# A change to a kernel

A Trainium2 kernel in Tile. Each change is traced through the code before it is run; then its result is given, and at the end why.

## The inputs

From the reference program:

~~~python
kernel_name = 'mk_adaln_ffn_d1_seqx_r2_9d275b'
~~~

The reference program's inputs, by name, type and shape:

~~~text
x: float32 [16, 512, 512]
fside_16xSxS_0: float32 [16, 512, 512]
cond_64: float32 [16, 64]
mask_BxS_bk0: bool [16, 512]
L0_cond_g_in: float32 [512]
L0_cond_null_attn_bias: float32 [16]
L0_cond_Wq: float32 [512, 1024]
L0_cond_Wkv: float32 [512, 128]
L0_cond_Wo: float32 [1024, 512]
L0_cond_g_out: float32 [512]
L0_ffn_norm_weight: float32 [512]
L0_ffn_router_weight: float32 [16, 512]
L0_ffn_router_bias: float32 [16]
L0_ffn_fc1_weight: float32 [16, 2048, 512]
L0_ffn_fc1_bias: float32 [16, 2048]
L0_ffn_fc2_weight: float32 [16, 512, 2048]
L0_ffn_fc2_bias: float32 [16, 512]
~~~

## The kernel

This version passes the check below. Parts that the changes do not touch are left out, as marked.

~~~python
from contextlib import ExitStack
import concourse.bass as bass
import concourse.tile as tile
from concourse import mybir
from concourse.masks import make_identity
from concourse._compat import with_exitstack
F32 = mybir.dt.float32
BF16 = mybir.dt.bfloat16
F16 = mybir.dt.float16
I32 = mybir.dt.int32
U8 = mybir.dt.uint8
AF = mybir.ActivationFunctionType
ALU = mybir.AluOpType
AX = mybir.AxisListType
PSUM = bass.MemoryType.PSUM
DRAM = bass.MemoryType.DRAM
P = 128
EPS = 1e-5
BIG = float(2.0**100)
@with_exitstack
def tile_adaln_ffn(
    ctx: ExitStack,
    tc: tile.TileContext,
    x: bass.AP,
    bias: bass.AP,
    null_kv: bass.AP,
    mask: bass.AP,
# ... lines 28 to 41 left out
):
    nc = tc.nc
    B, N, D = x.shape
    H = 2 * bias.shape[0]
    DH = null_kv.shape[1]
    E, _, F = fc1.shape
    NT = B * N
    TT = NT // P
    CAP = NT // E
    DC = D // P
    FC = F // P
    QB = N // P
    HP = H // 2
    NC = P // E
    CR = TT // NC
    G = CAP // P
    scale = DH ** -0.5
    assert 2 * DH == P and DC == QB == G == 4 and N == D == CAP == 512
    ext = [P * (q + 1) for q in range(QB)]
    off = [sum(ext[:q]) for q in range(QB)]
    SW = off[-1] + ext[-1]
    PB = 3 * (QB - 1) + QB
    toff = [sum(QB - k for k in range(kb)) for kb in range(QB)]
    TB = SW // P
    SQ = 32
    SN = P // SQ
    x_t = x.rearrange("b n d -> (b n) d")
    out_t = out.rearrange("b n d -> (b n) d")
    dram = ctx.enter_context(tc.tile_pool(name="dram", bufs=1, space=DRAM))
    table = dram.tile([NT, D], F32, name="table")
    gtab = dram.tile([NT, E], F32, name="gtab")
    ctab = dram.tile([E * TT, P], F32, name="ctab")
    causal = dram.tile([HP, P, 2, SW], F32, name="causal")
    keep = ctx.enter_context(tc.tile_pool(name="keep", bufs=1))
    ident = keep.tile([P, P], F32, name="ident")
    make_identity(nc, ident)
    lt = keep.tile([P, E, TT], F32, name="lt")
    ones = keep.tile([P, P], F32, name="ones")
    nc.vector.memset(ones, 1.0)
    same = keep.tile([P, P], F32, name="same")
    same_v = same.rearrange("p (e c) -> p e c", c=NC)
    nc.gpsimd.affine_select(
        out=same_v, in_=ones.rearrange("p (e c) -> p e c", c=NC), pattern=[[-NC, E], [0, NC]],
        compare_op=ALU.is_ge, fill=0.0, base=0, channel_multiplier=1,
    )
    nc.gpsimd.affine_select(
        out=same_v, in_=same_v, pattern=[[NC, E], [0, NC]],
        compare_op=ALU.is_ge, fill=0.0, base=NC - 1, channel_multiplier=-1,
    )
    ahead_of = keep.tile([P, P], F32, name="ahead_of")
    nc.gpsimd.affine_select(
        out=ahead_of, in_=same, pattern=[[1, P]], compare_op=ALU.is_ge, fill=0.0,
        base=-1, channel_multiplier=-1,
    )
    same16 = keep.tile([P, P], F16, name="same16")
    nc.vector.tensor_copy(same16, same)
    ahead16 = keep.tile([P, P], F16, name="ahead16")
    nc.vector.tensor_copy(ahead16, ahead_of)
    bits = keep.tile([P, 31], I32, name="bits")
    for k in range(31):
        nc.vector.memset(bits[:, k : k + 1], 1 << k)
    class Pinned:
        def __init__(self, engine):
            self.engine = engine
        def __getattr__(self, name):
            made = getattr(self.engine, name)
            return lambda *args, **kwargs: tc.keep_in_program_order(made(*args, **kwargs))
    te, ve, se, ge, sy = [
        Pinned(a) for a in (nc.tensor, nc.vector, nc.scalar, nc.gpsimd, nc.sync)
    ]
    with ExitStack() as st:
        const = st.enter_context(tc.tile_pool(name="const", bufs=1))
        work = st.enter_context(tc.tile_pool(name="work", bufs=2))
        xnp = st.enter_context(tc.tile_pool(name="xnp", bufs=QB))
        small = st.enter_context(tc.tile_pool(name="small", bufs=4))
        seq = st.enter_context(tc.tile_pool(name="seq", bufs=2))
        biasp = st.enter_context(tc.tile_pool(name="biasp", bufs=2))
        probs = st.enter_context(tc.tile_pool(name="probs", bufs=2))
        probd = st.enter_context(tc.tile_pool(name="probd", bufs=1))
        probt = st.enter_context(tc.tile_pool(name="probt", bufs=2))
        qap = st.enter_context(tc.tile_pool(name="qap", bufs=2))
        outp = st.enter_context(tc.tile_pool(name="outp", bufs=2 * HP - 2))
        ps_s = st.enter_context(tc.tile_pool(name="ps_s", bufs=4, space=PSUM))
        ps_t = st.enter_context(tc.tile_pool(name="ps_t", bufs=1, space=PSUM))
        ps_m = st.enter_context(tc.tile_pool(name="ps_m", bufs=3, space=PSUM))
        wkv_c = wkv.rearrange("(c p) n -> p c n", p=P)
        wvk_sb = const.tile([P, DC, 2 * DH], F32, name="wvk_sb")
        g_in_sb = const.tile([P, DC], F32, name="g_in_sb")
        wq_sb = const.tile([P, DC, H * DH], F32, name="wq_sb")
        nb_sb = const.tile([P, H], F32, name="nb_sb")
        nn_sb = const.tile([P, H], F32, name="nn_sb")
        vk_col = const.tile([P, 1], F32, name="vk_col")
        nv_col = const.tile([P, 1], F32, name="nv_col")
        wo_sb = const.tile([P, HP, D], F32, name="wo_sb")
        g_out_sb = const.tile([P, D], F32, name="g_out_sb")
        nw_sb = const.tile([P, D], F32, name="nw_sb")
        rw_sb = const.tile([P, DC, E], F32, name="rw_sb")
        rb_sb = const.tile([P, E], F32, name="rb_sb")
        x0 = {}
        for t in range(QB):
            x0[t] = work.tile([P, D], F32, name=f"x_0_{t}", tag="x" if t < 2 else "xf")
            nc.sync.dma_start(out=x0[t], in_=x_t[t * P : (t + 1) * P, :])
        for j in range(2):
            nc.scalar.dma_start(
# ... lines 146 to 161 left out
        def later_weights():
            ge.dma_start(out=wo_sb, in_=wo.rearrange("(c p) n -> p c n", p=P))
            ge.dma_start(out=g_out_sb, in_=g_out.partition_broadcast(P))
            ge.dma_start(out=nw_sb, in_=norm_w.partition_broadcast(P))
            ge.dma_start(out=rw_sb, in_=router_w.rearrange("(c p) e -> p c e", p=P))
            ge.dma_start(out=rb_sb, in_=router_b.partition_broadcast(P))
        mhalf = const.tile([P, 1], F32, name="mhalf")
        nc.vector.memset(mhalf, -0.5)
        one_sb = const.tile([P, P], BF16, name="one_sb")
# ... lines 171 to 174 left out
        for i in range(2):
            km = const.tile([P, N], BF16, name=f"km{i}")
            nc.vector.memset(km, 0.0)
            kms.append(km)
        class Norm:
            def __init__(self, tag):
                self.tag = tag
            def column(self, name, n=1):
                return small.tile([P, n], F32, name=f"{self.tag}_{name}", tag=f"{self.tag}_{name}")
            def inv_sqrt(self, src, mul):
                t = self.column("t")
                ve.tensor_scalar(t, src, mul, EPS, ALU.mult, ALU.add)
                r = self.column("r")
                ge.tensor_tensor(r, t, mhalf, ALU.pow)
                return r
            def measure(self, src):
                self.src = src
                s6 = self.column("s6", nc.vector.BN_STATS_DIM)
                ve.bn_stats(s6, src)
                self.mv = self.column("mv", nc.vector.BN_AGGR_DIM)
                ve.bn_aggr(self.mv, s6)
                self.r = self.inv_sqrt(self.mv[:, 1:2], 1.0)
            def apply(self, dst):
                ve.tensor_scalar(dst, self.src, self.mv[:, 0:1], self.r, ALU.subtract, ALU.mult)
        def load_bias(p):
            bt = biasp.tile([P, 2, SW], F32, name=f"bias_{p}", tag="bias")
            nc.sync.dma_start(out=bt, in_=causal[p % HP] if p >= HP else bias[p])
            return bt
        def mask_bias(p, bt):
            for q in range(QB):
                diag = bt[:, :, off[q] + ext[q] - P : off[q] + ext[q]]
                ge.affine_select(
                    out=diag, in_=diag, pattern=[[0, 2], [-1, P]],
                    compare_op=ALU.is_ge, fill=-BIG, base=0, channel_multiplier=1,
                )
            ge.dma_start(out=causal[p], in_=bt)
        class Sequence:
            def __init__(self, b):
                self.b = b
                self.xts, self.xns, self.ots, self.xfs, self.zs, self.zps = {}, {}, [], {}, {}, {}
            def load(self, t):
                b = self.b
                rows = slice(b * N + t * P, b * N + (t + 1) * P)
                xt = work.tile([P, D], F32, name=f"x_{b}_{t}", tag="x")
                nc.sync.dma_start(out=xt, in_=x_t[rows, :])
                self.xts[t] = xt
            def turn(self, t):
                if t == 0:
                    self.xnt = seq.tile([P, DC, N], F32, name=f"xnt_{self.b}", tag="xnt")
                odd = self.b == 0 and t % 2 == 1
                pool, tag = (ps_m, "m") if odd else (ps_t, "t")
                tp = pool.tile([P, DC, P], F32, name=f"xtp_{self.b}_{t}", tag=tag)
                for c in range(DC):
                    te.transpose(tp[:, c, :], self.xns[t][:, c * P : (c + 1) * P], ident)
                dst = self.xnt[:, :, t * P : (t + 1) * P]
                if odd:
                    for c in range(DC):
                        se.activation(dst[:, c, :], tp[:, c, :], AF.Copy, scale=g_in_sb[:, c : c + 1])
                else:
                    ve.tensor_tensor(
                        dst, tp, g_in_sb.unsqueeze(2).to_broadcast([P, DC, P]), ALU.mult
                    )
            def mask(self):
                m8 = small.tile([DH + 1, N], U8, name=f"m8_{self.b}", tag="m8", bufs=1)
                self.km = kms[self.b % 2]
                for r in (0, DH):
                    nc.sync.dma_start(out=m8[r : r + 1, :], in_=mask[self.b : self.b + 1, :])
                for r in (0, DH):
                    ve.tensor_scalar(
                        self.km[r : r + 1, :], m8[r : r + 1, :], BIG, -BIG, ALU.mult, ALU.add
                    )
            def keys_values(self, i):
                if i == 0:
                    self.ka = seq.tile([P, N], F32, name=f"ka_{self.b}", tag="ka")
                    self.vt = seq.tile([DH, N], F32, name=f"vt_{self.b}", tag="vt")
                toks = slice(i * N // 2, (i + 1) * N // 2)
                kp = ps_m.tile([P, N // 2], F32, name=f"kp_{self.b}_{i}", tag="m")
                for c in range(DC):
                    te.matmul(
                        kp, wvk_sb[:, c, :], self.xnt[:, c, toks], start=(c == 0), stop=(c == DC - 1)
                    )
                se.activation(self.ka[DH:, toks], kp[DH:, :], AF.Identity, bias=vk_col[DH:, :])
                ve.tensor_scalar(self.vt[:, toks], kp[:DH, :], vk_col[:DH, :], None, ALU.add)
                nc.sync.dma_start(out=self.ka[:DH, toks], in_=self.ka[DH:, toks])
            def turn_values(self):
                tp = ps_t.tile([P, QB, DH], F32, name=f"vtp_{self.b}", tag="t")
                for t in range(QB):
                    te.transpose(tp[:, t, :], self.vt[:, t * P : (t + 1) * P], ident[:DH, :DH])
                self.vp = seq.tile([P, QB, DH], F32, name=f"vp_{self.b}", tag="vp")
                se.copy(self.vp, tp)
            def project(self, t, i):
                b = self.b
                if i == 0:
                    self.zs[t] = work.tile([P, D], F32, name=f"z_{b}_{t}", tag="z")
                cols = slice(i * D // 2, (i + 1) * D // 2)
                op = ps_m.tile([P, D // 2], F32, name=f"op_{b}_{t}_{i}", tag="m")
                for c in range(HP):
                    te.matmul(
                        op, self.ots[c][:, t * P : (t + 1) * P], wo_sb[:, c, cols],
                        start=(c == 0), stop=(c == HP - 1),
                    )
                    if c == HP // 2 - 1:
                        yield
                se.copy(self.zs[t][:, cols], op)
            def project_part(self, t, cs):
                b = self.b
                op = ps_m.tile([P, D], F32, name=f"opp_{b}_{t}_{cs[0]}", tag="m")
# ... lines 282 to 286 left out
                if cs[0] == 0:
                    self.zps[t] = xnp.tile([P, D], F32, name=f"zp_{b}_{t}", tag="xn")
                    se.copy(self.zps[t], op)
                else:
                    self.zs[t] = self.zps[t]
                    ve.tensor_tensor(self.zs[t], op, self.zps[t], ALU.add)
            def turn_router(self, t):
                b = self.b
                xf = self.xfs.pop(t)
                self.rp = ps_m.tile([P, DC, P], F32, name=f"xfp_{b}_{t}", tag="m")
                for c in range(DC):
                    te.transpose(self.rp[:, c, :], xf[:, c * P : (c + 1) * P], ident)
                self.xft = work.tile([P, DC, P], F32, name=f"xft_{b}_{t}", tag="xft")
                se.copy(self.xft, self.rp)
            def logits(self, t):
                lp = self.rp[:, 0, :E]
                for c in range(DC):
                    te.matmul(
                        lp, self.xft[:, c, :], rw_sb[:, c, :], start=(c == 0), stop=(c == DC - 1)
                    )
                ve.tensor_tensor(lt[:, :, self.b * QB + t], lp, rb_sb, ALU.add)
        class InNorm:
            def __init__(self, sq, t):
                self.sq, self.t, self.norm = sq, t, Norm("ln")
            def a(self):
                self.norm.measure(self.sq.xts.pop(self.t))
            def b(self):
                xn = xnp.tile([P, D], F32, name=f"xn_{self.sq.b}_{self.t}", tag="xn")
                self.norm.apply(xn)
                self.sq.xns[self.t] = xn
            def c(self):
                pass
            d = root = c
        class OutNorm:
            def __init__(self, sq, t):
                self.sq, self.t, self.norm = sq, t, Norm("lo")
            def a(self):
                self.z = self.sq.zs.pop(self.t)
                self.norm.measure(self.z)
            def b(self, tail=False):
                self.norm.apply(self.z)
                (ve if tail else ge).tensor_tensor(self.z, self.z, g_out_sb, ALU.mult)
            def c(self):
                sq, t = self.sq, self.t
                self.xf = work.tile([P, D], F32, name=f"xf_{sq.b}_{t}", tag="xf")
                self.ss = small.tile([P, 1], F32, name=f"ss_{sq.b}_{t}", tag="ss")
                se.activation(self.xf, self.z, AF.Square, accum_out=self.ss)
            def root(self):
                self.rr = Norm("rms").inv_sqrt(self.ss, 1.0 / D)
            def d(self):
                sq, t = self.sq, self.t
                ve.scalar_tensor_tensor(self.xf, self.z, self.rr, nw_sb, ALU.mult, ALU.mult)
                row = sq.b * N + t * P
                nc.sync.dma_start(out=table[row : row + P, :], in_=self.xf)
                sq.xfs[t] = self.xf
        class Pair:
            def __init__(self, sq, hp):
                self.sq, self.hp = sq, hp
                self.name = f"{sq.b}_{hp}"
                self.sps = {}
            def queries(self):
                qp = ps_m.tile([P, N], F32, name=f"qp_{self.name}", tag="m")
                for c in range(DC):
                    te.matmul(
                        qp, wq_sb[:, c, self.hp * P : (self.hp + 1) * P], self.sq.xnt[:, c, :],
                        start=(c == 0), stop=(c == DC - 1),
                    )
                    if c == DC // 2 - 1:
                        yield
                self.qa = qap.tile([P, N], F32, name=f"qa_{self.name}", tag="qa")
                se.activation(self.qa, qp, AF.Copy, scale=scale)
            def scores(self, *blocks):
                sq = self.sq
                sps = [
                    ps_s.tile([P, N], F32, name=f"sp_{self.name}_{j}_{blocks[0]}", tag="s")
# ... lines 362 to 365 left out
                for q in blocks:
                    w = ext[q]
                    for j in range(2):
                        te.matmul(
# ... lines 370 to 379 left out
            def reduce(self, q, bias_t):
                if q == QB - 1:
                    self.pt = probs.tile([P, 2, PB, P], F32, name=f"p_{self.name}", tag="p")
                    self.nm = small.tile([P, 2, QB], F32, name=f"nm_{self.name}", tag="nm")
                    self.sm = small.tile([P, 2, QB], F32, name=f"sm_{self.name}", tag="sm")
                def blocks(a):
                    return a.rearrange("p (k c) -> p k c", c=P)
                for j in range(2):
                    h = 2 * self.hp + j
                    ve.tensor_tensor_reduce(
                        out=self.row(j, q), in0=blocks(self.sps[q][j]),
                        in1=blocks(bias_t[:, j, off[q] : off[q] + ext[q]]),
                        scale=-1.0, scalar=nn_sb[:, h : h + 1], op0=ALU.add, op1=ALU.min,
                        accum_out=self.nm[:, j, q : q + 1],
                    )
            def row(self, j, q):
                return self.pt[:, j, q : q + 3 * q + 1 : 3, :]
            def exps(self, q):
                for j in range(2):
                    cols = self.row(j, q)
                    se.activation(
                        cols, cols, AF.Exp, bias=self.nm[:, j, q : q + 1], scale=-1.0,
                        accum_out=self.sm[:, j, q : q + 1],
                    )
            def sums(self):
                hp = self.hp
                ne = small.tile([P, 2, QB], F32, name=f"ne_{self.name}", tag="ne")
                ve.tensor_tensor(
                    ne, self.nm, nb_sb[:, 2 * hp : 2 * hp + 2].unsqueeze(2).to_broadcast([P, 2, QB]),
                    ALU.add,
                )
                se.activation(ne, ne, AF.Exp)
                ve.tensor_tensor(self.sm, self.sm, ne, ALU.add)
                self.rs = small.tile([P, 2, QB], F32, name=f"rs_{self.name}", tag="rs")
                ve.reciprocal(self.rs, self.sm)
            def normalize(self, *qs):
                for q in qs:
                    for j in range(2):
                        cols, r = self.row(j, q), self.rs[:, j, q : q + 1]
                        if q > 0:
                            se.activation(cols, cols, AF.Copy, scale=r)
                        else:
                            ve.tensor_scalar_mul(cols, cols, r)
            def turn(self):
                self.squares = probd.tile([P, SN, 2, TB, SQ], F32, name=f"sq_{self.name}", tag="sq")
                for at, to, n in ((0, 0, 7), (8, 7, 2), (12, 9, 1)):
                    for j in range(2):
                        ve.transpose(
                            self.squares[:, :, j, to : to + n, :].rearrange("p b n i -> p n b i"),
                            self.pt[:, j, at : at + n, :].rearrange("p n (b i) -> p n b i", i=SQ),
                        )
                self.ptt = probt.tile([P, SN, 2, TB, SQ], F32, name=f"pt_{self.name}", tag="pt")
            def move(self, engine, some):
                for i in some:
                    a, b = divmod(i, SN)
                    engine.dma_start(
                        out=self.ptt[b * SQ : (b + 1) * SQ, a],
                        in_=self.squares[a * SQ : (a + 1) * SQ, b],
                    )
            def turn_last(self):
                self.ptt = probt.tile([P, SN, 2, TB, SQ], F32, name=f"pt_{self.name}", tag="pt")
                for j in range(2):
                    for i, kbs in enumerate(((0,), (1,), (2, 3))):
                        todo = [(kb, q) for kb in kbs for q in range(kb, QB)]
                        pool, tag = ((ps_t, "t"), (ps_s, "s"))[i % 2]
                        tp = pool.tile([P, len(todo), P], F32, name=f"tp_{j}_{i}", tag=tag)
# ... lines 446 to 450 left out
                        if i % 2 == 0:
                            se.copy(dst, src)
                        else:
                            ve.tensor_copy(dst, src)
            def attend(self):
                ap = ps_m.tile([P, N], F32, name=f"ap_{self.name}", tag="m")
                for kb in range(QB):
                    for j in range(2):
                        te.matmul(
                            ap[j * DH : (j + 1) * DH, kb * P :], self.sq.vp[:, kb, :],
                            self.ptt[:, :, j, toff[kb] : toff[kb] + QB - kb, :].rearrange(
                                "p a n i -> p n a i"
                            ),
                            start=(kb == 0), stop=(kb == QB - 1),
                        )
                ot = outp.tile([P, N], F32, name=f"ot_{self.name}", tag="ot")
                se.activation(ot, ap, AF.Identity, bias=nv_col)
                self.sq.ots.append(ot)
        def steps(*parts):
            for part in parts:
                if hasattr(part, "__next__"):
                    yield from part
                else:
                    part()
                yield
        def some(todo, n=None):
            while n is None or n > 0:
                if next(todo, todo) is todo:
                    return
                n = None if n is None else n - 1
        seqs = {b: Sequence(b) for b in range(B)}
        end = B - 1
        halves, norms, routes, first, ins, loads = {}, {}, {}, {}, {}, {}
        early = HP - 3
        for b in range(B):
            at = b * HP
            if b:
                beside = (
                    {1: (0,), 2: (1,), 3: (2,), 4: (3,), 5: (4, 5), 6: (6,), 7: (7,)} if b < end
                    else {1: (0, 1), 2: (2, 3), 3: (4, 5), 4: (6, 7)}
                )
                for k, hs in beside.items():
                    halves[at + k] = [(b - 1, h) for h in hs]
                for t, k in enumerate((3, 5, 6, 8) if b < end else (2, 3, 4, 5)):
                    norms[at + k] = (b - 1, t)
                for t, k in enumerate((4, 6, 7, 10) if b < end else (3, 4, 5, 6)):
                    routes[at + k] = (b - 1, t)
            if b + 1 <= end:
                ts, ks, v = ((0, 1, 2, 3), (2, 4), 5) if b else ((1, 2, 3, 4), (3, 5), 6)
                for t, k in enumerate(ts):
                    first.setdefault(at + k, []).append(lambda b=b, t=t: seqs[b + 1].turn(t))
                for i, k in enumerate(ks):
                    first.setdefault(at + k, []).append(lambda b=b, i=i: seqs[b + 1].keys_values(i))
                first.setdefault(at + v, []).append(lambda b=b: seqs[b + 1].turn_values())
                first.setdefault(at + 4, []).append(lambda b=b: seqs[b + 1].mask())
            if b + 2 <= end:
                for t, k in enumerate((1, 2, 4, 7) if b else (4, 5, 6, 7)):
                    ins[at + k] = [(b + 2, t)]
        ins[0], ins[1] = [(1, 0), (1, 1)], [(1, 2), (1, 3)]
        for p, tiles in ins.items():
            loads.setdefault(max(p - 2, -1), []).extend(tiles)
        seqs[0].xts = x0
        biases = {0: load_bias(0)}
        for pair in ((0, 1), (2, 3)):
            begun = [InNorm(seqs[0], t) for t in pair]
            for n in begun:
                n.a()
            for n in begun:
                n.b()
        mask_bias(0, biases[0])
        ve.tensor_scalar_mul(vk_col, vk_col, -1.0)
        for t in range(QB):
            seqs[0].turn(t)
        ve.tensor_scalar_mul(nn_sb, nb_sb, -1.0)
        seqs[0].mask()
        for i in range(2):
            seqs[0].keys_values(i)
        seqs[0].turn_values()
        ahead = Pair(seqs[0], 0)
        some(ahead.queries())
        for b, t in loads.get(-1, ()):
            seqs[b].load(t)
        now, behind, turned, late = None, None, None, ()
        for p in range(B * HP + 1):
            b, hp = divmod(p, HP)
            now, ahead = ahead, None
            if p + 1 < B * HP:
                biases[p + 1] = load_bias(p + 1)
                ahead = Pair(seqs[(p + 1) // HP], (p + 1) % HP)
            for c, t in loads.get(p, ()):
                seqs[c].load(t)
            bt = biases.pop(p, None)
            chains = [InNorm(seqs[c], t) for c, t in ins.get(p, ())]
            if p in norms:
                chains.append(OutNorm(seqs[norms[p][0]], norms[p][1]))
            second = steps(*[seqs[c].project(*divmod(h, 2)) for c, h in halves.get(p, ())])
            asked = ahead.queries() if ahead else steps()
            if now:
                now.scores(3)
                now.scores(2, 0)
                now.reduce(3, bt)
                now.exps(3)
                now.reduce(2, bt)
                now.reduce(0, bt)
                now.exps(2)
                now.exps(0)
            for n in late:
                n.root()
            if now and behind:
                behind.turn()
                behind.move(sy, range(6, SN * SN))
                behind.move(ge, range(6))
            if p + 1 < HP:
                mask_bias(p + 1, biases[p + 1])
            if p == 1:
                later_weights()
            if 0 <= p - HP < NT // P:
                rows = slice((p - HP) * P, (p - HP + 1) * P)
                sy.dma_start(out=out_t[rows, :], in_=x_t[rows, :])
            for n in late:
                n.d()
            some(asked, 1)
            if now:
                now.scores(1)
            else:
                behind.turn_last()
            some(asked)
            if now:
                now.reduce(1, bt)
                now.exps(1)
            some(second, 1)
            if p in routes:
                seqs[routes[p][0]].turn_router(routes[p][1])
            for n in chains:
                n.a()
# ... lines 586 to 591 left out
            if now:
                now.normalize(0)
                now.normalize(3)
            for part in first.get(p, ()):
                part()
            if now:
                now.normalize(2, 1)
            some(second, 2)
            if p in routes:
                seqs[routes[p][0]].logits(routes[p][1])
            some(second)
            for n in chains:
                n.c()
            late = chains
            for t in {HP - 2: (0,), HP - 1: (1,), HP: (2, 3)}.get(p - end * HP, ()):
                seqs[end].project_part(t, range(early))
            if not now:
                behind.attend()
            turned, behind = behind, now
        last = seqs[end]
        ve, se, ge, sy = nc.vector, nc.scalar, nc.gpsimd, nc.sync
        for t in range(QB):
            last.project_part(t, range(early, HP))
            n = OutNorm(last, t)
            n.a()
            n.b(tail=True)
            n.c()
            n.root()
            n.d()
        for t in range(QB):
            last.turn_router(t)
            last.logits(t)
    wp1 = ctx.enter_context(tc.tile_pool(name="wp1", bufs=4))
    wp2 = ctx.enter_context(tc.tile_pool(name="wp2", bufs=4))
    w2t = ctx.enter_context(tc.tile_pool(name="w2t", bufs=1))
    rt = ctx.enter_context(tc.tile_pool(name="rt", bufs=1))
    FQ = 4
    FW = F // 2 // FQ
    def weights(e):
        w1, w2 = [], []
        for i in range(FQ):
            w = wp1.tile([P, DC, 2, FW], F32, name=f"w1_{e}_{i}", tag="w1")
            for h in range(2):
                at = h * F // 2 + i * FW
                nc.sync.dma_start(
                    out=w[:, :, h, :], in_=fc1[e, :, at : at + FW].rearrange("(c p) f -> p c f", p=P)
                )
            w1.append(w)
        for i in range(FQ):
            w = wp2.tile([P, 2, FW // P, D], F32, name=f"w2_{e}_{i}", tag="w2")
            for h in range(2):
                at = h * F // 2 + i * FW
                nc.sync.dma_start(
                    out=w[:, h], in_=fc2[e, at : at + FW, :].rearrange("(c p) d -> p c d", p=P)
                )
            w2.append(w)
        return w1, w2
    blk = rt.tile([P, E, G], F32, name="blk")
    ridx = rt.tile([P, E, G], I32, name="ridx")
    slot = rt.tile([P, G], F32, name="slot")
    nc.gpsimd.iota(slot, pattern=[[P, G]], base=0, channel_multiplier=1,
                   allow_small_or_imprecise_dtypes=True)
    e64 = rt.tile([P, E, G], F32, name="e64")
    nc.gpsimd.iota(e64, pattern=[[TT, E], [0, G]], base=0, channel_multiplier=0,
                   allow_small_or_imprecise_dtypes=True)
    b1_sb = rt.tile([P, E, FC], F32, name="b1_sb")
    nc.sync.dma_start(out=b1_sb, in_=fc1_b.rearrange("p (e c) -> p e c", e=E))
    sel = w2t.tile([P, CR, P], F32, name="sel", tag="t2")
    gate = w2t.tile([P, E, TT], F32, name="gate", tag="t3")
    first = weights(0)
    xg_p = ctx.enter_context(tc.tile_pool(name="xg_p", bufs=1))
    sp = ctx.enter_context(tc.tile_pool(name="sp", bufs=2))
    hid = ctx.enter_context(tc.tile_pool(name="hid", bufs=FC // 2))
    yp = ctx.enter_context(tc.tile_pool(name="yp", bufs=3))
    te, ve, ge = [Pinned(a) for a in (nc.tensor, nc.vector, nc.gpsimd)]
    def find(e):
        cg = sp.tile([P, G, P], F32, name=f"cg_{e}", tag="cg", bufs=1)
        for g in range(G):
            ge.indirect_dma_start(
                out=cg[:, g, :], out_offset=None, in_=ctab[:, :],
                in_offset=bass.IndirectOffsetOnAxis(ap=ridx[:, e, g : g + 1], axis=0),
            )
        return cg
    def locate(e, cg):
        ve.tensor_tensor(cg, cg, slot.unsqueeze(2).to_broadcast([P, G, P]), ALU.is_le)
        wi = sp.tile([P, G], F32, name=f"wi_{e}", tag="wi")
        ve.tensor_reduce(wi, cg, AX.X, ALU.add)
        tok = sp.tile([P, G], I32, name=f"tok_{e}", tag="tok", bufs=3)
        ve.scalar_tensor_tensor(tok, blk[:, e, :], float(P), wi, ALU.mult, ALU.add)
        return tok
    def fetch(e, tok):
        xg = xg_p.tile([P, G, D], F32, name=f"xg_{e}", tag="xg")
        for g in range(G):
            ge.indirect_dma_start(
                out=xg[:, g, :], out_offset=None, in_=table[:, :],
                in_offset=bass.IndirectOffsetOnAxis(ap=tok[:, g : g + 1], axis=0),
            )
        return xg
    HC, HD, HT = FC // 2, DC // 2, CAP // 2
    def weight_sums(e, i, w):
        a = [[w[:, k * HD : (k + 1) * HD, h] for k in range(2)] for h in range(2)]
        t = wp1.tile([P, 3, HD, FW], F32, name=f"ws_{e}_{i}", tag="ws", bufs=3)
        s1, (s2, s3, s4) = a[1][0], [t[:, n] for n in range(3)]
        return (a, (s1, s2, s3, s4)), [
            lambda: ve.tensor_tensor(s3, a[0][0], a[1][0], ALU.subtract),
            lambda: ve.tensor_tensor(s1, a[1][0], a[1][1], ALU.add),
            lambda: ve.tensor_tensor(s2, s1, a[0][0], ALU.subtract),
            lambda: ve.tensor_tensor(s4, a[0][1], s2, ALU.subtract),
        ]
    def each(todo):
        for part in todo:
            part()
    with ExitStack() as st:
        big = st.enter_context(tc.tile_pool(name="big", bufs=1))
        sm = st.enter_context(tc.tile_pool(name="sm", bufs=2))
        ps_c = st.enter_context(tc.tile_pool(name="ps_c", bufs=2, space=PSUM))
        ps_w = st.enter_context(tc.tile_pool(name="ps_w", bufs=2, space=PSUM))
        CN = CR * P
        l2 = big.tile([P, CR, P], F32, name="l2")
        lt_v = lt.rearrange("p e (c r) -> p (e c) r", r=CR)
        for i in range(CR // 4):
            tp = ps_w.tile([P, 4, P], F32, name=f"ltp_{i}", tag="w")
            for r in range(4):
                nc.tensor.transpose(tp[:, r, :], lt_v[:, :, 4 * i + r], ident)
            if i % 2 == 0:
                nc.scalar.copy(l2[:, 4 * i : 4 * i + 4, :], tp)
            else:
                nc.vector.tensor_copy(l2[:, 4 * i : 4 * i + 4, :], tp)
        l2 = l2.rearrange("p r i -> p (r i)")
        def count(flags, than, op, red):
            nc.vector.tensor_scalar(flags, l2, than, None, op, ALU.add, accum_out=red)
        gt = sel.rearrange("p r i -> p (r i)")
        cand = None
        for k in range(31, -1, -1):
            red = sm.tile([P, 1], F16, name=f"red_{k}", tag="red")
            count(gt, 0.0 if cand is None else cand.bitcast(F32), ALU.is_ge, red)
            cnt = ps_c.tile([P, 1], F32, name=f"cnt_{k}", tag="cnt")
            nc.tensor.matmul(cnt, same16, red, start=True, stop=True)
            nxt = sm.tile([P, 1], I32, name=f"cand_{k}", tag="cand", bufs=3)
# ... lines 731 to 733 left out
            else:
                if k > 0:
                    up = sm.tile([P, 1], I32, name=f"up_{k}", tag="up")
                    nc.vector.tensor_tensor(up, cand, bits[:, k - 1 : k], ALU.bitwise_xor)
                else:
                    up = cand
                back = sm.tile([P, 1], I32, name=f"back_{k}", tag="back")
# ... lines 741 to 746 left out
        eq = big.tile([P, CN], F32, name="eq")
        red2 = sm.tile([P, 2], F16, name="red2")
        count(gt, thr, ALU.is_gt, red2[:, 0:1])
        count(eq, thr, ALU.is_equal, red2[:, 1:2])
        offp = ps_c.tile([P, 3], F32, name="offp", tag="offp", bufs=1)
        nc.tensor.matmul(offp[:, 0:2], ahead16, red2, start=True, stop=True)
        nc.tensor.matmul(offp[:, 2:3], same16, red2[:, 0:1], start=True, stop=True)
        offs = sm.tile([P, 2], F32, name="offs")
        nc.vector.tensor_copy(offs, offp[:, 0:2])
        room = sm.tile([P, 1], F32, name="room")
# ... lines 757 to 760 left out
        s_eq = big.tile([P, CN], F32, name="s_eq")
        ve.tensor_tensor_scan(s_eq, one_v, eq, 0.0, ALU.mult, ALU.add)
        upto = big.tile([P, CR, P], F32, name="upto")
        upto_f = upto.rearrange("p r i -> p (r i)")
        ve.tensor_scalar(upto_f, s_eq, offs[:, 1:2], room, ALU.add, ALU.min)
        ve.scalar_tensor_tensor(upto_f, s_gt, offs[:, 0:1], upto_f, ALU.add, ALU.add)
        ctab_v = ctab.rearrange("(p r) i -> p (r i)", r=CR)
        nc.sync.dma_start(out=ctab_v[0:NC, :], in_=upto_f[0:NC, :])
        nc.scalar.dma_start(out=ctab_v[NC:, :], in_=upto_f[NC:, :])
        spread = l2.rearrange("p (i r) -> p i r", r=CR)
        def tile_ends(es):
            n = es.stop - es.start
            rows = slice(es.start * NC, es.stop * NC)
            ve.tensor_tensor(
                spread[:, rows, :], ident[:, rows].unsqueeze(2).to_broadcast([P, n * NC, CR]),
                upto[:, :, P - 1].unsqueeze(1).to_broadcast([P, n * NC, CR]), ALU.mult,
            )
            ends = ps_w.tile([P, n, TT], F32, name=f"ends_{es.start}", tag="w")
            te.matmul(
                ends, ones, spread[:, rows, :].rearrange("p (e c) r -> p e (c r)", c=NC),
                start=True, stop=True,
            )
            return ends
        def slot_tiles(e, ends):
            flags = hid.tile([P, G, TT], F32, name=f"flags_{e}", tag="h")
            ve.tensor_tensor(
                flags, ends.unsqueeze(1).to_broadcast([P, G, TT]),
                slot.unsqueeze(2).to_broadcast([P, G, TT]), ALU.is_le,
            )
            ve.tensor_reduce(blk[:, e, :], flags, AX.X, ALU.add)
            ve.tensor_tensor(ridx[:, e, :], blk[:, e, :], e64[:, e, :], ALU.add)
# ... lines 792 to 794 left out
        for es in (slice(1, E // 2), slice(E // 2, E)):
            ends = tile_ends(es)
            kept = yp.tile([P, es.stop - es.start, TT], F32, name=f"kept_{es.start}", tag="y")
# ... lines 798 to 811 left out
    xe_p = ctx.enter_context(tc.tile_pool(name="xe_p", bufs=1))
    up = ctx.enter_context(tc.tile_pool(name="up", bufs=1))
    hsp = ctx.enter_context(tc.tile_pool(name="hsp", bufs=FC // 4))
    ps_x = ctx.enter_context(tc.tile_pool(name="ps_x", bufs=1, space=PSUM))
    ps_a = ctx.enter_context(tc.tile_pool(name="ps_a", bufs=2, space=PSUM))
    ps_r = ctx.enter_context(tc.tile_pool(name="ps_r", bufs=3, space=PSUM))
    def other_slot_tiles(i):
        es, kept = groups[i]
        for g in range(G):
            flags = sp.tile([P, es.stop - es.start, TT], F32, name=f"flags_{i}_{g}", tag="cg", bufs=1)
            ve.tensor_scalar(flags, kept, slot[:, g : g + 1], None, ALU.is_le)
            ve.tensor_reduce(blk[:, es, g], flags, AX.X, ALU.add)
        ve.tensor_tensor(ridx[:, es, :], blk[:, es, :], e64[:, es, :], ALU.add)
    def over_e(a):
        return a.unsqueeze(1).to_broadcast([P, E, TT])
    def shares():
        top = sp.tile([P, TT], F32, name="top", bufs=1)
        ve.tensor_reduce(top, lt.rearrange("p e t -> p t e"), AX.X, ALU.max)
        ve.tensor_tensor(gate, lt, over_e(top), ALU.subtract)
        nc.scalar.activation(gate, gate, AF.Exp)
        yield
        gate_v = gate.rearrange("p e (c r) -> p r (e c)", r=CR)
        for i in range(CR // 4):
            tp = ps_x.tile([P, 4, P], F32, name=f"selp_{i}", tag="x")
# ... lines 836 to 840 left out
        gs = sp.tile([P, TT], F32, name="gs", bufs=1)
        ve.tensor_reduce(gs, gate.rearrange("p e t -> p t e"), AX.X, ALU.add)
        none = sp.tile([P, TT], F32, name="none", bufs=1)
# ... lines 844 to 846 left out
        share = w2t.tile([P, TT, E], F32, name="share", tag="t4")
        ve.tensor_tensor(share.rearrange("p t e -> p e t"), gate, over_e(gs), ALU.mult)
        ge.dma_start(out=gtab.rearrange("(t p) e -> p t e", p=P), in_=share)
        yield
    class Expert:
        def __init__(self, e, ws):
            self.e = e
            self.w1, self.w2 = ws
            self.sums, self.hs, self.hsums = {}, {}, {}
        def load_b2(self):
            self.b2 = sp.tile([P, D], F32, name=f"b2_{self.e}", tag="b2", bufs=1)
            nc.sync.dma_start(out=self.b2, in_=fc2_b[self.e].partition_broadcast(P))
        def turn(self, g):
            if g == 0:
                self.xe = xe_p.tile([P, DC, CAP], F32, name=f"xe_{self.e}", tag="xe")
            tp = ps_x.tile([P, DC, P], F32, name=f"xgp_{self.e}_{g}", tag="x")
            for c in range(DC):
                te.transpose(tp[:, c, :], self.xg[:, g, c * P : (c + 1) * P], ident)
            dst = self.xe[:, :, g * P : (g + 1) * P]
            if self.e == 0 and g % 2 == 1:
                nc.scalar.copy(dst, tp)
            else:
                ve.tensor_copy(dst, tp)
        def slot_sums(self):
            b = [[self.xe[:, i * HD : (i + 1) * HD, j * HT : (j + 1) * HT] for j in range(2)]
                 for i in range(2)]
            t = xe_p.tile([P, 3, HD, HT], F32, name=f"xt_{self.e}", tag="xt")
            t1, (t2, t3, t4) = b[0][1], [t[:, i] for i in range(3)]
            ve.tensor_tensor(t3, b[1][1], b[0][1], ALU.subtract)
            ve.tensor_tensor(t1, b[0][1], b[0][0], ALU.subtract)
            ve.tensor_tensor(t2, b[1][1], t1, ALU.subtract)
            ve.tensor_tensor(t4, b[1][0], t2, ALU.subtract)
            self.b, self.t = b, (t1, t2, t3, t4)
        def weight_sums(self, i):
            self.sums[i], todo = weight_sums(self.e, i, self.w1[i])
            return todo
        def first_layer(self, m, beside):
            a, (s1, s2, s3, s4) = self.sums[m]
            b, (t1, t2, t3, t4) = self.b, self.t
            name = f"{self.e}_{m}"
            def product(out, w, x, start=True):
                for r in range(2):
                    for c in range(HD):
                        te.matmul(
                            out[:, r, :], w[:, c, r * P : (r + 1) * P], x[:, c, :],
                            start=start and r == c == 0, stop=(c == HD - 1),
                            skip_group_check=not start or r > 0,
                        )
            def bank(pool, tag, of):
                return pool.tile([P, 2, HT], F32, name=f"{of}_{name}", tag=tag)
            def gelu(a, h, r):
                f = h * HC + 2 * m + r
                nc.scalar.activation(a[0], a[1], AF.Gelu, bias=b1_sb[:, self.e, f : f + 1])
            each(beside[0])
            pa, pb, pc = bank(ps_a, "pa", "pa"), bank(ps_r, "r", "pb"), bank(ps_a, "pc", "pc")
            product(pa, a[0][0], b[0][0])
            product(pb, s2, t2)
            u2 = up.tile([P, 2, HT], F32, name=f"u2_{name}", tag="u2")
# ... lines 905 to 910 left out
            u3 = up.tile([P, 2, HT], F32, name=f"u3_{name}", tag="u3")
            ve.tensor_tensor(u3, u2, pd, ALU.add)
            low, high = self.hs[m] = [
                hid.tile([P, 2, CAP], F32, name=f"h_{self.e}_{h}_{m}", tag="h") for h in range(2)
# ... lines 915 to 931 left out
        def hidden_sums(self, m):
            low, high = self.hs[m]
            a = [[h[:, :, j * HT : (j + 1) * HT] for h in (low, high)] for j in range(2)]
            t = hsp.tile([P, 3, 2, HT], F32, name=f"hs_{self.e}_{m}", tag="hs")
            s1, (s2, s3, s4) = a[1][0], [t[:, i] for i in range(3)]
            self.hsums[m] = a, (s1, s2, s3, s4)
            return [
                lambda: ve.tensor_tensor(s3, a[0][0], a[1][0], ALU.subtract),
                lambda: ve.tensor_tensor(s1, a[1][0], a[1][1], ALU.add),
                lambda: ve.tensor_tensor(s2, s1, a[0][0], ALU.subtract),
                lambda: ve.tensor_tensor(s4, a[0][1], s2, ALU.subtract),
            ]
        def second_sums(self, m):
            w = self.w2[m]
            b = [[w[:, h, :, j * D // 2 : (j + 1) * D // 2] for j in range(2)] for h in range(2)]
            if m == 0:
                self.t2 = [
                    w2t.tile([P, FQ, FW // P, D // 2], F32, name=f"w2t_{self.e}_{i}", tag=f"t{i}")
# ... lines 950 to 953 left out
            self.bs[m] = b, (t1, t2, t3, t4)
            return [
                lambda: ve.tensor_tensor(t3, b[1][1], b[0][1], ALU.subtract),
                lambda: ve.tensor_tensor(t1, b[0][1], b[0][0], ALU.subtract),
                lambda: ve.tensor_tensor(t2, b[1][1], t1, ALU.subtract),
                lambda: ve.tensor_tensor(t4, b[1][0], t2, ALU.subtract),
            ]
        def second_layer(self, i, beside):
# ... lines 962 to 964 left out
            def product(out, pick_h, pick_w, start=True):
                nonlocal done
                for k in range(HC):
                    m, r = divmod(k, 2)
                    te.matmul(
                        out, pick_h(*hs[m])[:, r, i * P : (i + 1) * P], pick_w(*ws[m])[:, r, :],
                        start=start and k == 0, stop=(k == HC - 1), skip_group_check=not start,
                    )
                done += 1
                for part in beside.get(done, ()):
                    part()
            def bank(pool, tag):
                return pool.tile([P, D // 2], F32, name=f"{tag}_y_{name}_{done}", tag=tag)
            def finish(half, y):
                ve.tensor_tensor(y, y, self.b2, ALU.add)
                g = half * G // 2 + i
                nc.scalar.activation(y, y, AF.Copy, scale=self.gg[:, g, self.e : self.e + 1])
                ge.indirect_dma_start(
                    out=out_t,
                    out_offset=bass.IndirectOffsetOnAxis(ap=self.tok[:, g : g + 1], axis=0),
                    in_=y[:, :], in_offset=None, compute_op=ALU.add,
                )
            lo, hi = slice(0, D // 2), slice(D // 2, D)
            pa, pb, pc = bank(ps_a, "pa"), bank(ps_r, "r"), bank(ps_a, "pc")
            product(pa, lambda a, s: a[0][0], lambda b, t: b[0][0])
            product(pb, lambda a, s: s[1], lambda b, t: t[1])
            u2 = up.tile([P, D // 2], F32, name=f"u2_y_{name}", tag="u2")
            nc.scalar.copy(u2, pa)
            ve.tensor_tensor(u2, u2, pb, ALU.add)
            product(pc, lambda a, s: s[0], lambda b, t: t[0])
            pd = bank(ps_r, "r")
            product(pd, lambda a, s: s[2], lambda b, t: t[2])
            u3 = up.tile([P, D // 2], F32, name=f"u3_y_{name}", tag="u3")
            ve.tensor_tensor(u3, u2, pd, ALU.add)
            y1 = yp.tile([P, D], F32, name=f"y1_{name}", tag="y")
            ve.tensor_tensor(y1[:, hi], u3, pc, ALU.add)
            pe = bank(ps_r, "r")
            product(pe, lambda a, s: a[1][1], lambda b, t: t[3])
            ve.tensor_tensor(y1[:, lo], u3, pe, ALU.add)
            finish(1, y1)
            product(pa, lambda a, s: a[0][1], lambda b, t: b[1][0], start=False)
            y0 = yp.tile([P, D], F32, name=f"y0_{name}", tag="y")
            nc.scalar.copy(y0[:, lo], pa)
# ... lines 1008 to 1018 left out
    def some_share():
        next(share)
    for e in range(E):
# ... lines 1022 to 1025 left out
        def place(n):
            if n < E:
                toks[n] = locate(n, cgs.pop(n))
        def next_tokens():
            if nxt:
                nxt.tok = toks.pop(e + 1)
                nxt.xg = fetch(e + 1, nxt.tok)
        def gates():
            now.gg = sp.tile([P, G, E], F32, name=f"gg_{e}", tag="gg")
            for g in range(G):
                ge.indirect_dma_start(
                    out=now.gg[:, g, :], out_offset=None, in_=gtab[:, :],
                    in_offset=bass.IndirectOffsetOnAxis(ap=now.tok[:, g : g + 1], axis=0),
                )
# ... lines 1040 to 1063 left out
        besides = [{}, {}]
        def beside(i, n, part, *args):
            besides[i].setdefault(n, []).append(lambda: part(*args))
        def find_late():
            if e + 2 < E:
                cgs[e + 2] = find(e + 2)
# ... lines 1070 to 1083 left out
def kernel(**inputs):
# ... lines 1085 to 1087 left out
    def a(name):
        return np.asarray(inputs[name])
    E, F, D = a("L0_ffn_fc1_weight").shape
    bias = a("fside_16xSxS_0")
    bias = bias.reshape(bias.shape[0] // 2, 2, -1, P, bias.shape[2])
    bias = np.concatenate(
        [bias[:, :, q, :, : P * (q + 1)] for q in range(bias.shape[2])], axis=-1
    ).transpose(0, 2, 1, 3)
# ... lines 1096 to 1115 left out
    arrays, args = {}, []
    for name, value in given:
        value = np.ascontiguousarray(value)
        arrays[f"in_{name}_dram"] = value
        args.append(
            nc.dram_tensor(
# ... lines 1122 to 1124 left out
    args.append(
        nc.dram_tensor("out_0_dram", a("x").shape, mybir.dt.float32, kind="ExternalOutput").ap()
# ... lines 1127 to 1132 left out
~~~

## The check

Each version is built for the chip and then run in the instruction-level simulator with its race detector on. The run must end, and the outputs must be finite and agree with the reference within bounds. A version can fail by a data race, a semaphore race, a deadlock, NaN or inf, wrong values, a read of memory that it has not written, or a refusal by the build. The simulator fills memory that was never written with NaN and refuses most reads of bytes that still belong to an earlier tile. Tile gives a tile its slot at its first write; tiles of one tag take their slots in the order in which the code first writes them, while other ready work may be reordered; a deadlock over slots is found when the kernel is built.

## Change 1, to the kernel above

~~~diff
--- before.py
+++ after.py
@@ -105,7 +105,10 @@
             self.engine = engine
         def __getattr__(self, name):
             made = getattr(self.engine, name)
-            return lambda *args, **kwargs: tc.keep_in_program_order(made(*args, **kwargs))
+            def call(*args, **kwargs):
+                self.last = tc.keep_in_program_order(made(*args, **kwargs))
+                return self.last
+            return call
     te, ve, se, ge, sy = [
         Pinned(a) for a in (nc.tensor, nc.vector, nc.scalar, nc.gpsimd, nc.sync)
     ]
@@ -198,15 +201,16 @@
                 ve.tensor_scalar(dst, self.src, self.mv[:, 0:1], self.r, ALU.subtract, ALU.mult)
         def load_bias(p):
             bt = biasp.tile([P, 2, SW], F32, name=f"bias_{p}", tag="bias")
-            nc.sync.dma_start(out=bt, in_=causal[p % HP] if p >= HP else bias[p])
+            sy.dma_start(out=bt, in_=causal[p % HP] if p >= HP else bias[p])
             return bt
         def mask_bias(p, bt):
-            for q in range(QB):
-                diag = bt[:, :, off[q] + ext[q] - P : off[q] + ext[q]]
-                ge.affine_select(
-                    out=diag, in_=diag, pattern=[[0, 2], [-1, P]],
-                    compare_op=ALU.is_ge, fill=-BIG, base=0, channel_multiplier=1,
-                )
+            with tc.issue_after(ge.last.ins):
+                for q in range(QB):
+                    diag = bt[:, :, off[q] + ext[q] - P : off[q] + ext[q]]
+                    ge.affine_select(
+                        out=diag, in_=diag, pattern=[[0, 2], [-1, P]],
+                        compare_op=ALU.is_ge, fill=-BIG, base=0, channel_multiplier=1,
+                    )
             ge.dma_start(out=causal[p], in_=bt)
         class Sequence:
             def __init__(self, b):
@@ -216,7 +220,7 @@
                 b = self.b
                 rows = slice(b * N + t * P, b * N + (t + 1) * P)
                 xt = work.tile([P, D], F32, name=f"x_{b}_{t}", tag="x")
-                nc.sync.dma_start(out=xt, in_=x_t[rows, :])
+                sy.dma_start(out=xt, in_=x_t[rows, :])
                 self.xts[t] = xt
             def turn(self, t):
                 if t == 0:
@@ -508,7 +512,7 @@
                     ins[at + k] = [(b + 2, t)]
         ins[0], ins[1] = [(1, 0), (1, 1)], [(1, 2), (1, 3)]
         for p, tiles in ins.items():
-            loads.setdefault(max(p - 2, -1), []).extend(tiles)
+            loads.setdefault(max(p - 2, p // 2 - 1), []).extend(tiles)
         seqs[0].xts = x0
         biases = {0: load_bias(0)}
         for pair in ((0, 1), (2, 3)):
@@ -537,8 +541,6 @@
             if p + 1 < B * HP:
                 biases[p + 1] = load_bias(p + 1)
                 ahead = Pair(seqs[(p + 1) // HP], (p + 1) % HP)
-            for c, t in loads.get(p, ()):
-                seqs[c].load(t)
             bt = biases.pop(p, None)
             chains = [InNorm(seqs[c], t) for c, t in ins.get(p, ())]
             if p in norms:
@@ -567,6 +569,8 @@
             if 0 <= p - HP < NT // P:
                 rows = slice((p - HP) * P, (p - HP + 1) * P)
                 sy.dma_start(out=out_t[rows, :], in_=x_t[rows, :])
+            for c, t in loads.get(p, ()):
+                seqs[c].load(t)
             for n in late:
                 n.d()
             some(asked, 1)
~~~

### Trace

**Step 1, the hunks in order.**
- `Pinned.__getattr__` now returns `call`, which stores the result in `self.last`. Each pinned wrapper gets one new attribute.
- `load_bias` issues through `sy` instead of `nc.sync`. It writes tag "bias" (2 slots) and reads `bias` or `causal` in DRAM.
- `mask_bias` puts its four selects under `tc.issue_after(ge.last.ins)`. It touches the diagonal blocks of `bt`.
- `Sequence.load` issues through `sy` and writes tag "x" of `work` (2 slots).
- The key of `loads` becomes `max(p - 2, p // 2 - 1)`.
- In the main loop, the loads move from just after `load_bias(p + 1)` to after the `sy` copies of `out`.

**Step 2, `self.last`.** Is `ge.last` defined at the first `mask_bias(0, biases[0])`? `__getattr__` runs only for missing names, so an unset `last` would fall through to the engine. Before that call the two `InNorm` pairs run `n.a()`, and `inv_sqrt` there calls `ge.tensor_tensor(r, t, mhalf, ALU.pow)`, which sets `last` on the `ge` object. It is set. That `keep_in_program_order` returns an object carrying `.ins` is not printed, and nothing is guessed from it.

**Step 3, `issue_after`.** The anchor is the latest pinned gpsimd instruction, which already precedes the selects. At p = 0 of the main loop it is an earlier `ge` instruction: the causal store of `mask_bias(0)` or a later `ge` call. The added edge points from earlier to later on one queue, so by itself it closes no cycle. The selects work on SBUF, which GpSimd may access.

**Step 4, the key formula.**
- p = 0: max(-2, -1) = -1.
- p = 1: max(-1, 0 - 1) = -1.
- p = 2: max(0, 0) = 0.
- p = 3: max(1, 0) = 1.
- For p of 2 and up, p - 2 is at least p // 2 - 1.

Every key equals the old `max(p - 2, -1)`. Both `ins[0] = [(1, 0), (1, 1)]` and `ins[1] = [(1, 2), (1, 3)]` therefore land on key -1. `for b, t in loads.get(-1, ())` makes four loads before the loop: (1,0), (1,1), (1,2), (1,3).

**Step 5, slots of tag "x" at those four loads.** `work` has bufs=2. `x0[0]` and `x0[1]` hold the slots, since `x0[2]` and `x0[3]` take tag "xf". Load (1,0) takes the slot of `x0[0]` and load (1,1) that of `x0[1]`. Their readers are the `bn_stats` and `apply` of sequence 0, all written earlier, so both are served. Load (1,2) needs the slot of x_1_0. Its readers are the `bn_stats` in `n.a()` and the `tensor_scalar` in `apply`, which belong to the chains of p = 0. So load (1,2), an instruction ahead of the loop, waits for VectorE work inside iteration 0. The same holds for (1,3) and x_1_1.

**Step 6, what now stands behind load (1,2) on the sync queue?** It is a `sy` instruction, and so is `load_bias(1)`, written at the top of iteration 0. `keep_in_program_order` holds these pinned instructions, written directly one after another on sync, in program order, so the order is load (1,2), load (1,3), `load_bias(1)`. A DMA's semaphore waits happen on the issuing sequencer before dispatch, as the Trainium skill's "DMA: Bandwidth & Descriptors" states. A blocked load thus keeps `load_bias(1)` from being issued. Before the change both were plain `nc.sync` calls, and the ready bias load could be scheduled ahead of the blocked ones.

**Step 7, does iteration 0 need bias_1 before it frees x_1_0?** With p = 0, `if p + 1 < HP` holds, as the `beside` keys up to 7 suit HP = 8. `mask_bias(1, biases[1])` is therefore written. Its selects read and write bias_1, so they wait for `load_bias(1)` to land. They are `ge` calls, pinned in order. Later in the same iteration `for n in chains: n.a()` reaches `measure`, whose `inv_sqrt` issues `ge.tensor_tensor(r, t, mhalf, ALU.pow)`. That pow stands behind the selects on gpsimd. `apply` reads `self.r`, so it waits for the pow. Lines 586 to 591, where `b()` presumably stands, are left out. Their place cannot matter, because `apply` reads r wherever it is written.

**Step 8, the ring.** Load (1,2) waits for the slot of x_1_0, which waits for `apply` of (1,0). That waits for the pow of (1,0), which is behind the selects of `mask_bias(1)`. Those wait for `load_bias(1)`, which is behind load (1,2) on sync. Could another bias slot or x slot break it? bias_1 has its own free slot, but the block is queue order rather than space. Tag "x" has exactly two slots and is first written in code order. Nothing opens the ring, and it needs no special timing.

**Step 9, the moved load inside the loop.** At p = 4 the load is (2,2) for `ins[6]`. It needs the slot of x_2_0, read by the chains of p = 4. In the new position `behind.move(sy, ...)` of that iteration is already ahead of it, and the next `sy` work is `load_bias(6)` in iteration 5. The rest of iteration 4 uses bias_4, loaded in iteration 3, and no gpsimd work there waits for a later `sy` transfer. No cycle forms. At p = 7 the load (3,0) replaces x_2_2, consumed at p = 6, and at p = 10 the load (3,2) replaces x_3_0, consumed at p = 9. The move serves the steady state but leaves the four prologue loads where they were.

**Step 10, pinned bias loads in the loop.** At p = 8, `load_bias(9)` reads `causal[1]`, stored by `mask_bias(1)` in iteration 0, a tracked dependency that points backwards. Its slot belonged to bias_7, whose last reader is `reduce(1, bt)` of iteration 7. This is sound. No new operand shape, dtype or PSUM bank appears, and SBUF use does not grow.

**Step 11, weighing.** Data hazards on the moved loads are covered by Tile's tracking, so no race or stale read is in view. The one fault is the ring of step 8. It is certain on every schedule, and since one of its edges is a slot wait, it should show while the kernel is built. The forecast is a deadlock at load (1,2), before any output exists.

Verdict before the run: it deadlocks (chance of passing: 5 in 100).

### Result

The version deadlocked.

~~~text
DeadlockException: Deadlock detected!
Tile m8_2_1951 (needed by I-1952, InstDMACopy from kernel.py::245) is waiting for a slot of tag 'm8' of pool 'small' (bufs=1); all of that tag's slots are held by m8_1_934.
Tile x_1_2_324 (needed by I-325, InstDMACopy from kernel.py::109) is waiting for a slot of tag 'x' of pool 'work' (bufs=2); all of that tag's slots are held by x_1_0_320, x_1_1_322.
Tile sp_0_1_0_1_503 (needed by I-505, InstMatmult from kernel.py::109) is waiting for a slot of tag 's' of pool 'ps_s' (bufs=4); all of that tag's slots are held by sp_0_1_0_2_433, sp_0_1_0_3_427, sp_0_1_1_2_434, sp_0_1_1_3_428.
If the tiles on a line above must be live at the same time, raise bufs= for their tag or give some of them another tag.
  line 1132, in kernel: with tile.TileContext(nc) as tc:
~~~

## Trying a fix

Step 8 found this ring. In the message, x_1_2, needed by I-325, waits on tag 'x' (bufs=2), held by x_1_0 and x_1_1. The m8_2 and sp_0_1_0_1 lines follow from it. By step 4, p = 1 keys to -1; the repair must give 0.

~~~diff
--- before.py
+++ after.py
@@ -513,5 +513,5 @@
         ins[0], ins[1] = [(1, 0), (1, 1)], [(1, 2), (1, 3)]
         for p, tiles in ins.items():
-            loads.setdefault(max(p - 2, p // 2 - 1), []).extend(tiles)
+            loads.setdefault(max(p - 2, min(p - 1, 0)), []).extend(tiles)
         seqs[0].xts = x0
         biases = {0: load_bias(0)}
~~~

Keys become -1 for p = 0, 0 for p = 1 and p - 2 from p = 2 on. Loads (1,2) and (1,3) then follow load_bias(1) on sync, and the next sy work is load_bias(2), which nothing in iteration 0 needs. Tag "x" still has two slots, filled in the same order, and both tiles are loaded before their readers at p = 1. A fault in later pinned traffic or the issue_after edges could have been hidden, but the recount finds none. Chance of passing: 87 in 100.

The patched version passed the check.

The run confirms that the new key for p = 1 removes the deadlock; it does not isolate the `issue_after` hunk or the moved loads, and the patched version was not run on a chip. The patch cures the fault. It writes loads (1,2) and (1,3) inside iteration 0 instead of ahead of the loop, and keeps every pinned call of the change. That the m8_2 and sp_0_1_0_1 lines follow from the ring is a reading, not named by the message.

## Why change 1 failed

The deciding rule is that instructions kept in program order on one queue cannot pass one whose slot is not free, so nothing which frees that slot may depend on a later one. It comes from `keep_in_program_order` in the code and from Tile's handling of slots. Before the change `load_bias` and `Sequence.load` were plain `nc.sync` calls with the same keys, so the bias load could go ahead of a blocked load.

On a chip. The build stops while the instructions are being ordered, so no program exists and nothing reaches a chip.

The trace in hindsight. Steps 5 to 8 decided it, with four loads ahead of the loop on two slots. The keys of step 4 hold: -1, -1, 0, 1 for p = 0 to 3. The slot successions of step 9 hold too, x_2_2 to (3,0) and x_3_0 to (3,2). The message shows the blocked tile and its two holders; the gpsimd part of the ring is not named there and rests on the code. HP = 8 in step 7 was inferred from the `beside` keys, and the place of `b()` lies in left-out lines, as the trace said. The patched version agrees with steps 9 and 10 on the moved loads and the pinned bias loads, since it keeps both.

To carry over. When loads that used to be free to reorder are pinned to one queue, list every load written ahead of another and check that its slot is released without needing anything the later load brings. Where more loads are written before the loop than the tag has bufs, find what frees the slots of the later ones; the count alone is not a fault, since the same four loads passed while they were not pinned.
